# Dummy TensorE matmuls between the interleaved threshold steps of the sparsemax attention loop

A Trainium2 kernel in raw Bass, reviewed for correctness before it was run.

## The reference

~~~python
import numpy as np
import jax
import jax.numpy as jnp
def _softmax(x, axis=-1):
    return jax.nn.softmax(x, axis=axis)
def _gelu(x):
    return jax.nn.gelu(x, approximate=True)
def _silu(x):
    return jax.nn.silu(x)
def _sigmoid(x):
    return jax.nn.sigmoid(x)
def _layernorm(x, axis=-1, eps=1e-05):
    m = jnp.mean(x, axis=axis, keepdims=True)
    v = jnp.var(x, axis=axis, keepdims=True)
    return (x - m) / jnp.sqrt(v + eps)
def _scatter_add(tgt, idx, src, axis=0):
    return tgt.at[idx].add(src)
def _segment_sum(src, seg, n):
    return jax.ops.segment_sum(src, seg, n)
kernel_name = 'mk_flamingo_gated_d1_seqx_r4_e34afb'
def setup_inputs(seed: int=0):
    np.random.seed(seed)
    _w = jnp.asarray
    def _rec_inputs():
        import jax
        import jax.numpy as jnp
        _rk = jax.random.key(seed)
        x = -0.0002928 + 1 * jax.random.normal(jax.random.fold_in(_rk, 1), (2, 1024, 256), jnp.float32)
        _lenS = 1024 - jax.random.randint(jax.random.fold_in(_rk, 7), (2,), 0, max(1, 1024 // 4) + 1, jnp.int32)
        _lenS2 = 77 - jax.random.randint(jax.random.fold_in(_rk, 8), (2,), 0, max(1, 77 // 4) + 1, jnp.int32)
        _ctx_1024P = jax.random.normal(jax.random.fold_in(_rk, 11), (2, 16, 256), jnp.float32)
        _ctx_1024c = jax.random.dirichlet(jax.random.fold_in(_rk, 511), 0.3 * jnp.ones((16,), jnp.float32), (2, 77))
        _ctx_1024t = jnp.einsum('bsk,bkd->bsd', _ctx_1024c, _ctx_1024P)
        _ctx_1024t = _ctx_1024t * jax.lax.rsqrt(jnp.mean(jnp.square(_ctx_1024t)) + 1e-12) * 0.953939
        ctx_1024 = -1.39393e-06 + 0.999914 * (_ctx_1024t + 0.3 * jax.random.normal(jax.random.fold_in(_rk, 611), (2, 77, 256), jnp.float32))
        _g = jax.random.normal(jax.random.fold_in(_rk, 9001), (2, 1), jnp.float32)
        _g = jnp.sign(_g) * jnp.maximum(jnp.abs(_g), 1.0) + (_g == 0) * 1.0
        g_xattn = _g[0]
        g_ffn = _g[1]
        return (x, ctx_1024, g_xattn, g_ffn)
    x, ctx_1024, g_xattn, g_ffn = _rec_inputs()
    def _L0_xattn_setup():
        import jax, jax.numpy as jnp
        import numpy as np
        D_MODEL = 256
        N_HEADS = 16
        HEAD_DIM = D_MODEL // N_HEADS
        def sparsemax(x):
            x = x - jnp.max(x, axis=-1, keepdims=True)
            zs = -jnp.sort(-x, axis=-1)
            L = x.shape[-1]
            rho = jnp.arange(1, L + 1, dtype=x.dtype)
            cssv = jnp.cumsum(zs, axis=-1) - 1.0
            support = zs > cssv / rho
            k = jnp.maximum(jnp.sum(support, axis=-1, keepdims=True), 1)
            tau = jnp.take_along_axis(cssv, k - 1, axis=-1) / k.astype(x.dtype)
            return jnp.clip(x - tau, 0.0)
        def _split_heads(x):
            B, L, _ = x.shape
            return x.reshape(B, L, N_HEADS, HEAD_DIM).transpose(0, 2, 1, 3)
        key = jax.random.key(seed)
        ks = jax.random.split(key, 11)
        B, L = (2, 512)
        s = 0.02
        inp = {'q': jax.random.normal(ks[0], (B, L, D_MODEL), jnp.float32), 'k': jax.random.normal(ks[1], (B, L, D_MODEL), jnp.float32), 'v': jax.random.normal(ks[2], (B, L, D_MODEL), jnp.float32), 'Wq': jax.random.normal(ks[3], (D_MODEL, D_MODEL), jnp.float32) * s, 'bq': jnp.zeros((D_MODEL,), jnp.float32), 'Wk': jax.random.normal(ks[4], (D_MODEL, D_MODEL), jnp.float32) * s, 'bk': jnp.zeros((D_MODEL,), jnp.float32), 'Wv': jax.random.normal(ks[5], (D_MODEL, D_MODEL), jnp.float32) * s, 'bv': jnp.zeros((D_MODEL,), jnp.float32), 'Wo': jax.random.normal(ks[6], (D_MODEL, D_MODEL), jnp.float32) * s, 'bo': jnp.zeros((D_MODEL,), jnp.float32)}
        return inp
    _L0_xattn_all = _L0_xattn_setup()
    _L0_xattn_in = {k: v for k, v in _L0_xattn_all.items() if k in ('Wq', 'bq', 'Wk', 'bk', 'Wv', 'bv', 'Wo', 'bo')}
    del _L0_xattn_all
    def _L0_ffn_setup():
        import math
        import jax, jax.numpy as jnp
        import numpy as np
        NUM_EXPERTS = 8
        CAPACITY_FACTOR = 1.5
        key = jax.random.key(seed)
        ks = jax.random.split(key, 4)
        B, T, D, F, E = (4, 512, 256, 1024, NUM_EXPERTS)
        scale = 0.02
        return {'x': jax.random.normal(ks[0], (B, T, D), dtype=jnp.float32), 'router_w': jax.random.normal(ks[1], (E, D), dtype=jnp.float32) * scale, 'w1': jax.random.normal(ks[2], (E, D, F), dtype=jnp.float32) * scale, 'b1': jnp.zeros((E, F), dtype=jnp.float32), 'w2': jax.random.normal(ks[3], (E, F, D), dtype=jnp.float32) * scale, 'b2': jnp.zeros((E, D), dtype=jnp.float32)}
    _L0_ffn_all = _L0_ffn_setup()
    _L0_ffn_in = {k: v for k, v in _L0_ffn_all.items() if k in ('router_w', 'w1', 'b1', 'w2', 'b2')}
    del _L0_ffn_all
    return {'x': x, 'ctx_1024': ctx_1024, 'g_xattn': g_xattn, 'g_ffn': g_ffn, 'L0_xattn_Wq': _L0_xattn_in['Wq'], 'L0_xattn_bq': _L0_xattn_in['bq'], 'L0_xattn_Wk': _L0_xattn_in['Wk'], 'L0_xattn_bk': _L0_xattn_in['bk'], 'L0_xattn_Wv': _L0_xattn_in['Wv'], 'L0_xattn_bv': _L0_xattn_in['bv'], 'L0_xattn_Wo': _L0_xattn_in['Wo'], 'L0_xattn_bo': _L0_xattn_in['bo'], 'L0_ffn_router_w': _L0_ffn_in['router_w'], 'L0_ffn_w1': _L0_ffn_in['w1'], 'L0_ffn_b1': _L0_ffn_in['b1'], 'L0_ffn_w2': _L0_ffn_in['w2'], 'L0_ffn_b2': _L0_ffn_in['b2']}
def reference(x, ctx_1024, g_xattn, g_ffn, L0_xattn_Wq, L0_xattn_bq, L0_xattn_Wk, L0_xattn_bk, L0_xattn_Wv, L0_xattn_bv, L0_xattn_Wo, L0_xattn_bo, L0_ffn_router_w, L0_ffn_w1, L0_ffn_b1, L0_ffn_w2, L0_ffn_b2):
    import jax
    import jax.numpy as jnp
    def _L0_xattn_ref(q, k, v, Wq, bq, Wk, bk, Wv, bv, Wo, bo):
        import jax, jax.numpy as jnp
        import numpy as np
        D_MODEL = 256
        N_HEADS = 16
        HEAD_DIM = D_MODEL // N_HEADS
        def sparsemax(x):
            x = x - jnp.max(x, axis=-1, keepdims=True)
            zs = -jnp.sort(-x, axis=-1)
            L = x.shape[-1]
            rho = jnp.arange(1, L + 1, dtype=x.dtype)
            cssv = jnp.cumsum(zs, axis=-1) - 1.0
            support = zs > cssv / rho
            k = jnp.maximum(jnp.sum(support, axis=-1, keepdims=True), 1)
            tau = jnp.take_along_axis(cssv, k - 1, axis=-1) / k.astype(x.dtype)
            return jnp.clip(x - tau, 0.0)
        def _split_heads(x):
            B, L, _ = x.shape
            return x.reshape(B, L, N_HEADS, HEAD_DIM).transpose(0, 2, 1, 3)
        qh = _split_heads(q @ Wq + bq)
        kh = _split_heads(k @ Wk + bk)
        vh = _split_heads(v @ Wv + bv)
        scale = HEAD_DIM ** (-0.5)
        scores = jnp.einsum('bhqd,bhkd->bhqk', qh, kh) * scale
        attn = sparsemax(scores)
        out = jnp.einsum('bhqk,bhkd->bhqd', attn, vh)
        B, L = (q.shape[0], q.shape[1])
        out = out.transpose(0, 2, 1, 3).reshape(B, L, D_MODEL)
        return out @ Wo + bo
    def _L0_ffn_ref(x, router_w, w1, b1, w2, b2):
        import math
        import jax, jax.numpy as jnp
        import numpy as np
        NUM_EXPERTS = 8
        CAPACITY_FACTOR = 1.5
        B, T, D = x.shape
        E = router_w.shape[0]
        N = B * T
        C = max(math.ceil(CAPACITY_FACTOR * N / E), 1)
        x_flat = x.reshape(N, D)
        logits = x_flat @ router_w.T
        probs = jax.nn.softmax(logits, axis=-1)
        chosen_e = jnp.argmax(probs, axis=-1)
        chosen_p = jnp.max(probs, axis=-1)
        onehot = jax.nn.one_hot(chosen_e, E, dtype=jnp.float32)
        pos = jnp.take_along_axis(jnp.cumsum(onehot, axis=0), chosen_e[:, None], axis=1)[:, 0] - 1.0
        pos = pos.astype(jnp.int32)
        kept = pos < C
        pos_c = jnp.clip(pos, 0, C - 1)
        buf = jnp.zeros((E, C, D), dtype=x.dtype).at[chosen_e, pos_c].add(x_flat * kept[:, None].astype(x.dtype))
        h = jax.nn.gelu(jnp.einsum('ecd,edf->ecf', buf, w1) + b1[:, None, :], approximate=False)
        eo = jnp.einsum('ecf,efd->ecd', h, w2) + b2[:, None, :]
        y = eo[chosen_e, pos_c] * (chosen_p * kept.astype(x.dtype))[:, None]
        return y.reshape(B, T, D)
    x = x + jnp.tanh(g_xattn[0]) * _L0_xattn_ref(_layernorm(x, axis=-1), ctx_1024, ctx_1024, L0_xattn_Wq, L0_xattn_bq, L0_xattn_Wk, L0_xattn_bk, L0_xattn_Wv, L0_xattn_bv, L0_xattn_Wo, L0_xattn_bo)
    x = x + jnp.tanh(g_ffn[0]) * _L0_ffn_ref(_layernorm(x, axis=-1), L0_ffn_router_w, L0_ffn_w1, L0_ffn_b1, L0_ffn_w2, L0_ffn_b2)
    return x
_drawn_inputs = setup_inputs
def setup_inputs(seed=0):
    import zlib
    import numpy as np
    out = dict(_drawn_inputs(seed))
    spreads = {'L0_xattn_bq': (0.0, 0.595),
     'L0_xattn_bk': (0.0, 0.8),
     'L0_xattn_bv': (0.0, 0.311),
     'L0_xattn_bo': (0.0, 0.1),
     'L0_ffn_b1': (0.0, 0.8),
     'L0_ffn_b2': (0.0, 0.413)}
    factors = {'L0_ffn_w1': 2.711}
    for name, (base, spread) in spreads.items():
        noise = np.random.default_rng([zlib.crc32(name.encode()), seed]).standard_normal(out[name].shape)
        drawn = base * np.exp(spread * noise) if base else spread * noise
        out[name] = jnp.asarray(drawn.astype(out[name].dtype))
    for name, factor in factors.items():
        out[name] = (out[name] * factor).astype(out[name].dtype)
    return out
~~~

## The kernel before

This version passed the check below.

Parts that the change does not touch are left out, as marked.

~~~python
from contextlib import ExitStack
import numpy as np
import concourse.bass as bass
from concourse import mybir
ALU = mybir.AluOpType
ACT = mybir.ActivationFunctionType
F32 = mybir.dt.float32
BF16 = mybir.dt.bfloat16
FP16 = mybir.dt.float16
I32 = mybir.dt.int32
U32 = mybir.dt.uint32
AX_X = mybir.AxisListType.X
P = 128
B = 2
T = 1024
N = B * T
D = 256
DH = D // P
H = 16
HD = D // H
HH = H // DH
L = 77
E = 8
F = 1024
FT = F // P
CAP = -(-3 * N // (2 * E))
CT = CAP // P
NCH = N // P
CB = T // P
KT = -(-HH * L // P)
KW = KT * P
W = DH * KW
NT = DH * KT
EPS = 1e-5
PIECES = ((0, 4), (4, NT))
COARSE = 4
FINE = 2
GENERAL = 32
LIMIT = 1e-10
GUESS = (0.0497, -0.1, 0.22)
C_ID = 0
C_TRI = C_ID + P
C_ONE = C_TRI + P
C_HEAD = C_ONE + P
C_IND = C_HEAD + HH
C_IOTA = C_IND + NT * H
C_REV = C_IOTA + E
C_BASE = C_REV + E
C_ROW = C_BASE + E
C_ALL = C_ROW + 1
# ... lines 51 to 80 left out
def flamingo_layer(nc, x_d, ctx_d, gx_d, gf_d, wq_d, bq_d, wk_d, bk_d, wv_d, bv_d, wo_d, bo_d,
                   rw_d, w1_d, b1_d, w2_d, b2_d, cst_d, sel_d, neg_d, out_d):
    with ExitStack() as ctx:
        def sb(name, shape, dt=F32):
            return ctx.enter_context(nc.sbuf_tensor(name, shape, dt))
        def psum(name, shape, dt=F32):
            return ctx.enter_context(nc.psum_tensor(name, shape, dt))
        def sem(name):
            return ctx.enter_context(nc.semaphore(name))
# ... lines 90 to 125 left out
        KB = sb("KB", [P, B, W])
        VB = sb("VB", [P, B, NT, P])
# ... lines 128 to 170 left out
        buf_d = nc.dram_tensor("dispatch_rows", [E * CAP + P, D], F32).ap()
        eo_d = nc.dram_tensor("expert_rows", [E * CAP, D], F32).ap()
        S = [psum(f"S{s}", [P, 3 * 512]) for s in range(B)]
        X = [psum(f"X{s}", [P, 512]) for s in range(B)]
        XT = [X[s][0:2 * H, 64:128].bitcast(BF16) for s in range(B)]
# ... lines 176 to 575 left out
                        dve.wait_ge(q.sum[s], q.SM * (i + 1))
                        nc.vector.tensor_scalar(step[:, s, :], X[s][:, 0:H], -1.0, None, ALU.add).then_inc(q.res[s], 1)
                    for s in range(B):
                        c = i + CB * s
                        dve.wait_ge(q.x1[s], i + 2)
                        nc.vector.bn_stats(stats[:, bass.ds(c, 1), :].squeeze(1), x1[:, bass.ds(c, 1), :].squeeze(1)).then_inc(q.st, 1)
                    for s in range(B):
                        dve.wait_ge(q.res[s], i + 2)
                        link(nc.vector.tensor_tensor(rest[:, s, :], step[:, s, :], step[:, s, :], ALU.mult))
                        link(nc.vector.tensor_tensor(off[:, s, :], off[:, s, :], rest[:, s, :], ALU.max))
                    assert q.general or link.n + before == per_chunk
                dve.wait_ge(q.st, NCH)
            dve.wait_ge(s_zero, 32)
            attend(first)
            link(nc.vector.tensor_reduce(out=flag[:, 0:1], in_=off[:].rearrange("p b h -> p (b h)"), axis=AX_X, op=ALU.max))
            nc.vector.tensor_scalar(flag[:, 1:2], flag[:, 0:1], LIMIT, None, ALU.is_gt).then_inc(s_flp, 1)
            dve.wait_ge(s_fls, 1)
            nc.vector.tensor_scalar(flagi[:], X[0][0:1, 0:1], 1.0, None, ALU.min).then_inc(s_flag, 1)
            with unless_converged(dve):
                attend(general)
            norm_scales()
            dve.wait_ge(s_sd, 2)
            link(nc.vector.reciprocal(rs[:], sd[:]))
            def norm(i, s):
                c = i + CB * s
                dve.wait_ge(s_n2t[s], i + 1)
                dve.wait_ge(s_n2p[s], i + 1)
                nc.vector.tensor_scalar(xn[:, s:s + 1, :], x1[:, bass.ds(c, 1), :], mv[:, bass.ds(c, 1), 0:1].squeeze(2),
                                        rs[:, bass.ds(c, 1)], ALU.subtract, ALU.mult).then_inc(s_n2[s], 1)
            def logits(i, s):
                dve.wait_ge(s_lgp[s], i + 1)
                nc.vector.tensor_copy(lg[:, bass.ds(i + CB * s, 1), :], S[s][:, 0:E].unsqueeze(1)).then_inc(s_lgc[s], 1)
            for s in range(B):
                norm(0, s)
            with dve.Fori(0, CB - 1) as i:
                for s in range(B):
                    norm(i + 1, s)
                    logits(i, s)
            for s in range(B):
                logits(CB - 1, s)
            for s in range(B):
                dve.wait_ge(s_lgc[s], CB + 1)
            wide = lambda ap: ap.unsqueeze(2).to_broadcast([P, NCH, E])
            each = lambda c: cst[:, c:c + E].unsqueeze(1).to_broadcast([P, NCH, E])
            link(nc.vector.tensor_reduce(out=lmax[:], in_=lg[:], axis=AX_X, op=ALU.max))
            nc.vector.tensor_tensor(t3[:], lg[:], wide(lmax[:]), ALU.subtract).then_inc(s_sh, 1)
            link(nc.vector.tensor_tensor(oh[:], lg[:], wide(lmax[:]), ALU.is_equal))
            link(nc.vector.tensor_tensor(oh[:], oh[:], each(C_REV), ALU.mult))
            link(nc.vector.tensor_reduce(out=t2[:], in_=oh[:], axis=AX_X, op=ALU.max))
            link(nc.vector.tensor_tensor(oh[:], wide(t2[:]), each(C_REV), ALU.is_equal))
            nc.vector.tensor_copy(ohb[:], oh[:]).then_inc(s_ohb, 1)
            dve.wait_ge(s_ex, 1)
            link(nc.vector.tensor_reduce(out=t2[:], in_=t3[:], axis=AX_X, op=ALU.add))
            link(nc.vector.reciprocal(gate[:], t2[:]))
            link(nc.vector.tensor_scalar(gate[:], gate[:], tg[:, 1:2], None, ALU.mult))
            link(nc.vector.tensor_tensor(t3[:], oh[:], each(C_BASE), ALU.mult))
            link(nc.vector.tensor_reduce(out=base[:], in_=t3[:], axis=AX_X, op=ALU.add))
            dve.wait_ge(s_pos, 1)
            link(nc.vector.tensor_tensor(t3[:], X[0][:, 0:NCH * E].rearrange("p (c e) -> p c e", e=E), oh[:], ALU.mult))
            link(nc.vector.tensor_reduce(out=pos[:], in_=t3[:], axis=AX_X, op=ALU.add))
            link(nc.vector.tensor_scalar(kept[:], pos[:], float(CAP), None, ALU.is_lt))
            link(nc.vector.tensor_tensor(gate[:], gate[:], kept[:], ALU.mult))
            link(nc.vector.tensor_tensor(dstf[:], base[:], pos[:], ALU.add))
            link(nc.vector.tensor_scalar(dstf[:], dstf[:], cst[:, C_ROW:C_ROW + 1], None, ALU.subtract))
            link(nc.vector.tensor_tensor(dstf[:], dstf[:], kept[:], ALU.mult))
            link(nc.vector.tensor_scalar(dsti[:], dstf[:], cst[:, C_ROW:C_ROW + 1], None, ALU.add))
            link(nc.vector.tensor_scalar(pos[:], pos[:], float(CAP - 1), None, ALU.min))
            nc.vector.tensor_tensor(srci[:], base[:], pos[:], ALU.add).then_inc(s_idx, 1)
            with dve.Fori(0, E // 2) as i:
                for s in range(2):
                    e = 2 * i + s
                    dve.wait_ge(s_bt, e + 1)
                    for k in range(DH):
                        nc.vector.tensor_copy(bufT[:, s, k, :], X[k][:, 0:CAP]).then_inc(s_btc, 1)
                    dve.wait_ge(s_b2[s], 16 * i + 16)
                    dve.wait_ge(s_eod[s], 16 * (i + 1))
                    for t in range(CT):
                        dve.wait_ge(s_eo, CT * e + t + 1)
                        nc.vector.tensor_tensor(eo[:, s, t, :], S[1][:, 512 * t:512 * t + D], b2b[:, s, :], ALU.add).then_inc(s_eoc, 1)
            for k in range(4):
                dve.wait_ge(s_yg[k], 64)
                for c in range(4 * k, 4 * k + 4):
                    nc.vector.scalar_tensor_tensor(x1[:, c, :], yg[:, c, :], gate[:, c:c + 1], x1[:, c, :],
                                                   ALU.mult, ALU.add).then_inc(s_fin, 1)
        @block.tensor
        def _(pe):
            mm = nc.tensor.matmul
            def acc(out, lhsT, rhs, first):
                return mm(out, lhsT, rhs, start=first, stop=True, skip_group_check=True)
            for s in range(B):
                pe.sem_inc(s_xt[s], 1)
                pe.sem_inc(s_n2t[s], 1)
            pe.wait_ge(s_cst, 16)
            pe.wait_ge(s_ctx, 16)
            for b in range(B):
                for k in range(DH):
                    n = b * DH + k
                    last = nc.tensor.transpose(X[1][:, n * L:(n + 1) * L], cx[:, b, k * P:(k + 1) * P], ident[0:L, 0:L])
            last.then_inc(s_cxT, 1)
            pe.wait_ge(s_small, 16 * 8)
            nc.tensor.transpose(X[0][:, 0:4], rows[0:4, :], ident[0:4, 0:4])
            for k in range(DH):
                nc.tensor.transpose(X[0][:, 8 + k * E:8 + (k + 1) * E], rw[:, k * P:(k + 1) * P], ident[0:E, 0:E])
            nc.tensor.transpose(X[0][:, 64:64 + E * FT], b1r[:], ident[0:E * FT, 0:E * FT]).then_inc(s_smT, 1)
            pe.wait_ge(s_cxc, 1)
            pe.wait_ge(s_wk, 16)
            for n in range(B * DH):
                b, g = divmod(n, DH)
                for k in range(DH):
                    last = mm(S[0][:, n * P:n * P + L], wk[:, k, g * P:(g + 1) * P], cxT[:, b, k, :], start=k == 0, stop=k == DH - 1)
            last.then_inc(s_kp, 1)
            pe.wait_ge(s_w, 48)
            for b in range(B):
                out = S[1][0:L, b * D:(b + 1) * D]
                for k in range(DH):
                    mm(out, cxT[:, b, k, :], wv[:, k, :], start=k == 0, stop=False)
                last = mm(out, ones_row[:, 0:L], bvr[:], start=False, stop=True)
            last.then_inc(s_vp, 1)
            pe.wait_ge(s_kc, 1)
            pe.wait_ge(s_vs, 1)
            pe.wait_ge(s_sel, 16)
            for g in range(DH):
                for t in range(KT):
                    last = mm(S[g][:, t * D:(t + 1) * D].rearrange("p (b c) -> p b c", b=B), sel[:, t * P:(t + 1) * P],
                              vs[:, :, g * P:(g + 1) * P], start=True, stop=True)
                last.then_inc(s_sp, 1)
            pe.wait_ge(s_smc, 1)
            pe.wait_ge(s_vc, 1)
            def turn_input(i, s):
                pe.wait_ge(s_xn[s], i + 1)
                for k in range(DH):
                    last = nc.tensor.transpose(X[s][:, k * P:(k + 1) * P], xn[:, s, k * P:(k + 1) * P], ident)
                last.then_inc(s_xt[s], 1)
            def queries(i, s):
                pe.wait_ge(s_xc[s], i + 1)
                pe.wait_ge(s_qc[s], i + 1)
                for g in range(DH):
                    for k in range(DH):
                        last = mm(S[s][:, g * P:(g + 1) * P], wq[:, k, g * P:(g + 1) * P], xnT[:, s, k, :],
                                  start=k == 0, stop=k == DH - 1)
                last.then_inc(s_qp[s], 1)
            for s in range(B):
                turn_input(0, s)
            with pe.Fori(0, CB - 1) as i:
                for s in range(B):
                    queries(i, s)
                    turn_input(i + 1, s)
            for s in range(B):
                queries(CB - 1, s)
            for s in range(B):
                pe.wait_ge(s_qc[s], CB + 1)
            def attend(q):
                def scores(i, s):
                    pe.wait_ge(q.relu[s], q.SC * (i + 1))
                    pe.wait_ge(q.x1[s], i + 1)
                    for a, b in PIECES:
                        for t in range(a, b):
                            last = acc(S[s][:, t * P:(t + 1) * P], KB[:, s, t * P:(t + 1) * P],
                                       qT[:, t // KT, bass.ds(i * P + T * s, P)], t % 4 == 0)
                        last.then_inc(q.score[s], 1)
                def add(out, s, part, ind, n, first=False):
                    for t in range(*PIECES[n]):
                        last = acc(out, part[:, s, t * P:(t + 1) * P], ind[:, t, :], first and t == 0)
                    return last
                def sums(i, s, k):
                    if q.general or k == 0:
                        pe.wait_ge(q.res[s], i + 1)
                    for n in range(2):
                        pe.wait_ge(q.relu[s], q.SC * (i + 1) + 2 * k + n + 1)
                        last = add(X[s][:, 0:H], s, r16, indb, n, n == 0)
                        if q.masked(k):
                            pe.wait_ge(q.mask[s], q.MK * i + q.masks(k) + n + 1)
                            last = add(X[s][:, H:2 * H], s, msk, indb, n)
                        if q.fine(k):
                            last = add(X[s][:, 0:H], s, rlo, indh, n)
                    last.then_inc(q.sum[s], 1)
                def result_sums(i, s):
                    pe.wait_ge(q.fin[s], 2 * i + 2)
                    for n in range(2):
                        add(X[s][:, 0:H], s, r16, indb, n, n == 0)
                        last = add(X[s][:, 0:H], s, rlo, indh, n)
                    last.then_inc(q.sum[s], 1)
                def turn(i, s, k):
                    pe.wait_ge(q.step[s], q.steps * i + k + 1)
                    nc.tensor.transpose(XT[s][0:q.rows(k), :], parts[:, s, 0:q.rows(k)], identb[:]).then_inc(q.stT[s], 1)
                def move(i, s, k):
                    neg = negb if q.fine(k) else nega
                    pe.wait_ge(q.stc[s], q.steps * i + k + 1)
                    for a, b in PIECES:
                        for t in range(a, b):
                            last = acc(S[s][:, t * P:(t + 1) * P], neg[:, t * P:(t + 1) * P], partsT[:, s, :], False)
                        last.then_inc(q.score[s], 1)
                def keep_warm(s, n):
                    for _ in range(n):
                        mm(X[s][:, 128:512], identb[:], negb[:, 0:512 - 128], start=True, stop=True)
                with pe.Fori(0, CB) as i:
                    for s in range(B):
                        scores(i, s)
                    def step(k):
                        sums(i, 0, k)
                        keep_warm(1, 0)
                        turn(i, 0, k)
                        sums(i, 1, k)
                        move(i, 0, k)
                        keep_warm(0, 0)
                        turn(i, 1, k)
                        move(i, 1, k)
                    q.loop(pe, step)
                    for s in range(B):
                        pe.wait_ge(q.relu[s], q.SC * (i + 2))
                        for t in range(NT):
                            g = t // KT
                            last = acc(S[s][:, 512 + g * P:512 + (g + 1) * P], VB[:, s, t, :], r32[:, s, t * P:(t + 1) * P], t == 0)
                        last.then_inc(q.o[s], 1)
                    for s in range(B):
                        result_sums(i, s)
                    for s in range(B):
                        pe.wait_ge(q.oc[s], i + 1)
                        for g in range(DH):
                            last = mm(S[s][:, 1024:1024 + D], oT[:, s, g, :], wo[:, g, :], start=g == 0, stop=g == DH - 1)
                        last.then_inc(q.y[s], 1)
                for s in range(B):
                    pe.wait_ge(q.x1[s], CB + 1)
                    pe.wait_ge(q.res[s], CB + 1)
            attend(first)
            pe.wait_ge(s_flp, 1)
            mm(X[0][:, 0:1], cst[:, C_ONE:C_ONE + P], flag[:, 1:2], start=True, stop=True).then_inc(s_fls, 1)
            with unless_converged(pe):
                attend(general)
            def turn_normed(i, s):
                pe.wait_ge(s_n2[s], i + 1)
                for k in range(DH):
                    last = nc.tensor.transpose(X[s][:, k * P:(k + 1) * P], xn[:, s, k * P:(k + 1) * P], ident)
                last.then_inc(s_n2t[s], 1)
            def logits(i, s):
                pe.wait_ge(s_n2c[s], i + 1)
                pe.wait_ge(s_lgc[s], i + 1)
                for k in range(DH):
                    last = mm(S[s][:, 0:E], xnT[:, s, k, :], rwT[:, k, :], start=k == 0, stop=k == DH - 1)
                last.then_inc(s_lgp[s], 1)
            for s in range(B):
                turn_normed(0, s)
            with pe.Fori(0, CB - 1) as i:
                for s in range(B):
                    logits(i, s)
                    turn_normed(i + 1, s)
            for s in range(B):
                logits(CB - 1, s)
            pe.wait_ge(s_ohb, 1)
            for s in range(B):
                pe.wait_ge(s_lgc[s], CB + 1)
            acc(X[0][:, 0:NCH * E], trib[:], ohb[:].rearrange("p c e -> p (c e)"), True)
            for c in range(1, NCH):
                last = acc(X[0][:, c * E:NCH * E].rearrange("p (c e) -> p c e", e=E), onesb[:],
                           ohb[:, c - 1:c, :].to_broadcast([P, NCH - c, E]), False)
            last.then_inc(s_pos, 1)
            pe.wait_ge(s_idx, 1)
            def turn_rows(i, s):
                pe.wait_ge(s_buf[s], 16 * i + 16)
                pe.wait_ge(s_btc, DH * (2 * i + s + 1))
                for k in range(DH):
                    for t in range(CT):
                        last = nc.tensor.transpose(X[k][:, t * P:(t + 1) * P], bufr[:, s, t, k * P:(k + 1) * P], ident)
                last.then_inc(s_bt, 1)
            def up(i, s, f):
                e = 2 * i + s
                if f == 0:
                    pe.wait_ge(s_w1[s], 16 * i + 16)
                    pe.wait_ge(s_btc, DH * (e + 2))
                if f >= 2:
                    pe.wait_ge(s_ge, FT * (e + 1) + f - 1)
                else:
                    pe.wait_ge(s_ge, FT * (e + 1))
                for k in range(DH):
                    last = mm(S[0][:, (f % 2) * 512:(f % 2) * 512 + CAP], w1[:, s, k, f * P:(f + 1) * P], bufT[:, s, k, :],
                              start=k == 0, stop=k == DH - 1)
                last.then_inc(s_h, 1)
            def down(i, s, f):
                e = 2 * i + s
                if f == 0:
                    pe.wait_ge(s_w2[s], 16 * i + 16)
                    pe.wait_ge(s_eoc, CT * (e + 1))
                pe.wait_ge(s_ge, FT * (e + 1) + f + 1)
                for t in range(CT):
                    last = mm(S[1][:, 512 * t:512 * t + D], hT[:, f, t * P:(t + 1) * P], w2[:, s, f, :],
                              start=f == 0, stop=f == FT - 1)
                    if f == FT - 1:
                        last.then_inc(s_eo, 1)
            def expert(i, s, more):
                up(i, s, 0)
                for f in range(1, FT):
                    up(i, s, f)
                    down(i, s, f - 1)
                if more:
                    turn_rows(i + s, 1 - s)
                down(i, s, FT - 1)
            turn_rows(0, 0)
            with pe.Fori(0, E // 2 - 1) as i:
                for s in range(2):
                    expert(i, s, True)
            expert(E // 2 - 1, 0, True)
            expert(E // 2 - 1, 1, False)
_INPUTS = {
    "x": "x", "ctx_1024": "ctx", "g_xattn": "gx", "g_ffn": "gf",
    "L0_xattn_Wq": "wq", "L0_xattn_bq": "bq", "L0_xattn_Wk": "wk", "L0_xattn_bk": "bk",
    "L0_xattn_Wv": "wv", "L0_xattn_bv": "bv", "L0_xattn_Wo": "wo", "L0_xattn_bo": "bo",
    "L0_ffn_router_w": "rw", "L0_ffn_w1": "w1", "L0_ffn_b1": "b1", "L0_ffn_w2": "w2", "L0_ffn_b2": "b2",
}
def kernel(**inputs):
    import concourse.bacc as bacc
    from concourse.bass_utils import run_bass_kernel_spmd
    nc = bacc.Bacc("TRN2", target_bir_lowering=False, num_devices=1)
    arrays, args = {}, []
    for name, short in _INPUTS.items():
        a = np.ascontiguousarray(inputs[name])
        if name == "x":
            a = a.reshape(N, D)
        arrays[f"{short}_dram"] = a
    for name, a in constants().items():
        arrays[f"{name}_dram"] = a
    for name, a in arrays.items():
        args.append(nc.dram_tensor(name, a.shape, mybir.dt.from_np(a.dtype), kind="ExternalInput").ap())
    args.append(nc.dram_tensor("out_dram", (N, D), F32, kind="ExternalOutput").ap())
    flamingo_layer(nc, *args)
    r = run_bass_kernel_spmd(nc, [arrays], core_ids=[0])
    return r.results[0]["out_dram"].reshape(B, T, D)
~~~

## The change

The attention loop alternates two query slots, and TensorE idles while other engines turn one slot's sums into a threshold step. The change gives the existing `keep_warm` helper non-zero counts: three throwaway matmuls after slot 0's sums and two after slot 0's move. This keeps the array busy so that its clock is not throttled. Results go to columns 128 to 511 of the other slot's `X` bank, which nothing reads.

~~~diff
--- before.py
+++ after.py
@@ -772,13 +772,13 @@
                     for s in range(B):
                         scores(i, s)
                     def step(k):
                         sums(i, 0, k)
-                        keep_warm(1, 0)
+                        keep_warm(1, 3)
                         turn(i, 0, k)
                         sums(i, 1, k)
                         move(i, 0, k)
-                        keep_warm(0, 0)
+                        keep_warm(0, 2)
                         turn(i, 1, k)
                         move(i, 1, k)
                     q.loop(pe, step)
                     for s in range(B):
~~~

## The check

The check is the build for the chip, then a run in the instruction-level simulator with its race detector on. The run must end, and the outputs must be finite and agree with the reference within bounds. The ways it can end:

A. it passes
B. a data race: two accesses to the same memory (SBUF, PSUM or DRAM) that nothing orders, a PSUM bank conflict among them
C. a semaphore race: a wait that different increments can meet, or an increment or clear that is not ordered with a wait and can change what the wait sees
D. deadlock or hang: instructions wait on each other for ever, whether the build finds the cycle, the simulator stops, or the run times out
E. NaN or inf turns up in an output or on the way
F. wrong values: finite, but they differ from the reference by more than the check allows
G. a read of memory that was never written or still holds another tile's data, or an access out of bounds
H. the build refuses the kernel: no space, an operand or instruction that the hardware rules do not allow, or a check of the builder such as low-precision accumulation
I. the chip stops the program with an error

## The review, before the run

**What now executes.** `mm(X[s][:, 128:512], identb[:], negb[:, 0:512 - 128], start=True, stop=True)` now runs five times per step. Both counts were zero, so this matmul was never traced in the version that passed.

**Bytes.** `X[s]` is `[P, 512]` fp32, exactly one PSUM bank. Sums use columns 0:16, mask sums 16:32 and `XT` 64:128. The dummy output, 128:512, is 384 columns, stays inside the bank and overlaps none of them. Its values are never read in this phase.

**Accumulation bits.** `start=True` clears the written bits of the whole bank, as the Trainium skill's PSUM page says. That is harmful only in the middle of a group. `keep_warm(1, 3)` comes before `sums(i, 1, k)`, whose first matmul starts afresh. `keep_warm(0, 2)` comes after slot 0's group is closed, and the next user of `X[0]` is `sums` or `result_sums`, both of which start afresh. The transpose does not accumulate. Safe.

**Semaphores.** The dummies neither wait nor increment, so no count changes. No new deadlock or ambiguous wait.

**Bank X[0], `keep_warm(0, 2)`.** `move(i, 0, k)` has just waited for `q.stc[0]`. The copy of `XT[0]` is therefore done, and so are the sum reads that fed `q.step[0]`. Ordered, provided that no hidden code reads the sums after signalling the step.

**Bank X[1], `keep_warm(1, 3)`, k ≥ 1.** `move(i, 1, k - 1)` waited for `q.stc[1]`. Ordered in the same way.

**Bank X[1], `keep_warm(1, 3)`, k = 0, i ≥ 1.** This is the place that deserves the least trust.
- The previous chunk ended with `result_sums(i - 1, 1)` into `X[1]`.
- VectorE reads that with `tensor_scalar(step[:, s, :], X[s][:, 0:H], ...).then_inc(q.res[s], 1)`.
- The matching TensorE wait, `pe.wait_ge(q.res[s], i + 1)` for s = 1, sits inside `sums(i, 1, 0)`. That is after the dummies.
- `sums(i, 0, 0)` waits only for `q.res[0]`, and VectorE issues slot 0's read before slot 1's.

The other waits passed before that point are `q.oc`, `q.relu`, `q.x1` and `q.score`-driven work.
- `q.x1` does not visibly cover the read: the residual reads stand directly in front of VectorE's own wait on `q.x1`, so the increment comes from earlier VectorE code or from another engine.
- `q.relu[0]` for step 0 follows the fresh scores. It would cover the read if VectorE made that relu, or if the engine that made it had waited for the read.
- A mask wait would cover it only if step 0 is masked, and if VectorE writes the mask or the engine that writes it had waited for the read. The `GUESS` constants suggest an unmasked first step.

So TensorE writes bank `X[1]` with nothing visible ordering it after VectorE's read of that bank. The bytes are disjoint, but the skill's PSUM page makes the unit of conflict bank × quadrant, and both accesses span all four quadrants. In time the read probably finishes a microsecond or more earlier, so only a detector that works from orderings at bank granularity would object. The rest of the kernel respects banks strictly: `PIECES` splits at tile 4, which is column 512, and `up` alternates banks.

**First trip.** At i = 0 of the first pass the last earlier `X[1]` readers are the input transposes' copies, covered by `s_xc` in `queries`. Safe.

**Shapes and dtypes.** The contraction needs `negb` to have 128 partitions like `identb`; its declaration is not shown. `move` uses all rows of `negb`, so whatever rows it has are initialised. If `negb` had only 2H = 32 rows, the build would refuse the matmul. 384 columns fit one bank.

**Numerics.** No result depends on the dummies.

Closing the gap would need `q.res[1] >= i + 1` to be waited for before the first dummy of a chunk.

Chances: A 40%, B 45%, C 1%, D 1%, E 1%, F 2%, G 2%, H 7%, I 1%.
Forecast: B.

## The result

The version failed with a data race.

~~~text
PsumBankConflict: PSUM bank conflict (core 0): PE WRITE(X1) and the earlier DVE READ(X1) both use PSUM bank 7, partitions 0-31, and nothing orders them: the earlier instruction is DVE instruction #173 and engine PE is only synchronized with DVE instructions through #172. Two engines may not access one 2048-byte PSUM bank within the same 32-partition quadrant at the same time, reads included and whether or not their bytes overlap (here partitions 0-127 on DVE and 0-127 on PE): the bank is one single-ported RAM per partition and the hardware does not arbitrate. On trn2 the NEFF runs to completion and NRT reports TRAINIUM_NC_ERROR_TYPE_PSUM_COLLISION (NRT_EXEC_COMPLETED_WITH_ERR, code 1004), a colliding read can return corrupted data and a colliding Activation or DVE write is mostly dropped; measured for every pairing of a PE write, an Activation read or write and a DVE read or write in one block, clean across quadrants and across banks. Order the two with a semaphore wait, or put them on different banks. (neuron-cc's scheduler fences such pairs, in a pass concourse does not run; Tile serializes the accesses to each PSUM bank.)
Prior Instruction I-1122 : DVE TensorScalarPtr wait:S[a_sum1]>=R[DVE_tmp_1117] out=[dt.float32@step_set+16:[[32, 128], [1, 16]]] in=[dt.float32@X1_set:[[512, 128], [1, 16]], -1] op0=AluOpType.add reverse0=False op1=AluOpType.bypass reverse1=False apply_transpose=False is_tensor_scalar_addr=False is_scalar_tensor_tensor=False is_tensor_tensor_scan=False negate_second_output=False  update:S[a_res1]++1
Current Instruction I-1748 :  PE Matmult out=[dt.float32@X1_set+128:[[512, 128], [1, 384]]] in=[dt.bfloat16@negb_set:[[1280, 128], [1, 384]], dt.bfloat16@identb_set:[[128, 128], [1, 128]]] start_tensor_calc=True stop_tensor_calc=True tile_size=(128, 128) tile_position=(0, 0) 
~~~

## The repair

A later version passed the same check. Against the failing version:

~~~diff
--- before.py
+++ after.py
@@ -722,30 +722,29 @@
                     turn_input(i + 1, s)
             for s in range(B):
                 queries(CB - 1, s)
             for s in range(B):
                 pe.wait_ge(s_qc[s], CB + 1)
             def attend(q):
                 def scores(i, s):
                     pe.wait_ge(q.relu[s], q.SC * (i + 1))
                     pe.wait_ge(q.x1[s], i + 1)
+                    pe.wait_ge(q.res[s], i + 1)
                     for a, b in PIECES:
                         for t in range(a, b):
                             last = acc(S[s][:, t * P:(t + 1) * P], KB[:, s, t * P:(t + 1) * P],
                                        qT[:, t // KT, bass.ds(i * P + T * s, P)], t % 4 == 0)
                         last.then_inc(q.score[s], 1)
                 def add(out, s, part, ind, n, first=False):
                     for t in range(*PIECES[n]):
                         last = acc(out, part[:, s, t * P:(t + 1) * P], ind[:, t, :], first and t == 0)
                     return last
                 def sums(i, s, k):
-                    if q.general or k == 0:
-                        pe.wait_ge(q.res[s], i + 1)
                     for n in range(2):
                         pe.wait_ge(q.relu[s], q.SC * (i + 1) + 2 * k + n + 1)
                         last = add(X[s][:, 0:H], s, r16, indb, n, n == 0)
                         if q.masked(k):
                             pe.wait_ge(q.mask[s], q.MK * i + q.masks(k) + n + 1)
                             last = add(X[s][:, H:2 * H], s, msk, indb, n)
                         if q.fine(k):
                             last = add(X[s][:, 0:H], s, rlo, indh, n)
                     last.then_inc(q.sum[s], 1)
@@ -767,19 +766,19 @@
                         last.then_inc(q.score[s], 1)
                 def keep_warm(s, n):
                     for _ in range(n):
                         mm(X[s][:, 128:512], identb[:], negb[:, 0:512 - 128], start=True, stop=True)
                 with pe.Fori(0, CB) as i:
                     for s in range(B):
                         scores(i, s)
                     def step(k):
                         sums(i, 0, k)
-                        keep_warm(1, 3)
+                        keep_warm(1, 2)
                         turn(i, 0, k)
                         sums(i, 1, k)
                         move(i, 0, k)
                         keep_warm(0, 2)
                         turn(i, 1, k)
                         move(i, 1, k)
                     q.loop(pe, step)
                     for s in range(B):
                         pe.wait_ge(q.relu[s], q.SC * (i + 2))
~~~

## Which parts matter

Each of these was run through the same check:

- only the part of the repair at lines 731 to 731 (from `for a, b in PIECES:`) of the failing version: passed the check
- only the part of the repair at lines 741 to 742 (from `if q.general or k == 0:`) of the failing version: failed with a data race, as before
- only the part of the repair at lines 776 to 776 (from `keep_warm(1, 3)`) of the failing version: failed with a data race, as before

## Why

**The fault.** `keep_warm(1, 3)` makes TensorE write slot 1's bank, `X[1]`, before TensorE has waited for VectorE's last read of that bank in the previous chunk. The missing order is between these two instructions:

- The read is `nc.vector.tensor_scalar(step[:, s, :], X[s][:, 0:H], -1.0, None, ALU.add).then_inc(q.res[s], 1)` with s = 1. The message shows it as `TensorScalarPtr`, with input `X1_set` (16 columns), output `step_set+16`, a wait on `a_sum1` and an increment of `a_res1`.
- The write is `mm(X[s][:, 128:512], ...)`. The message shows a PE `Matmult` to `X1_set+128`, 384 columns, reading `negb` and `identb`. That is the body of `keep_warm` with s = 1.

**Order of events.** At the end of a chunk, `result_sums(i, 1)` fills `X[1]` and increments `q.sum[1]`. VectorE then reads `X[1]` and increments `q.res[1]`.

In the next chunk TensorE issues the scores and then `sums(i, 0, 0)`, whose wait with s = 0 is only for `q.res[0]`. It then issues the dummies into `X[1]`. The wait for `q.res[1]` comes later in code order, inside `sums(i, 1, 0)`.

VectorE issues the slot 0 residual read just before the slot 1 read. The message says that PE is synchronized "only" through DVE #172 while the read is #173. That agrees with #172 being the slot 0 read, reached through `q.res[0]`. The identification is an inference; the message does not name #172.

The bytes do not overlap: columns 0:16 against 128:512. The message states that this does not help, because bank and 32-partition quadrant are the unit. In the version before, both counts were zero. The first write to `X[1]` in a chunk was then the one in `sums(i, 1, 0)`, after its own wait.

**The repair.** The new line `pe.wait_ge(q.res[s], i + 1)` in `scores` removes the fault. Run alone, with three dummies still in place, it passed.

`scores` runs for both slots before the first step, so every write to either `X` bank in the chunk now follows the residual reads of the previous one. The count is right. VectorE itself waits for `i + 2` after its increment in trip i, so the value starts at 1, and `i + 1` on TensorE means that trip i − 1's read is done. This is a real semaphore order, not a way to quiet the check. No cycle is visible: the increment waits for `q.sum[s]`, which comes from `result_sums`, issued by TensorE before the new wait, and the run with this line ended.

**The other parts.**
- Dropping `if q.general or k == 0: pe.wait_ge(q.res[s], i + 1)` from `sums` failed alone. It is tidying: once `scores` holds the same wait for the same value, the later one adds nothing.
- Going from three dummies to two failed alone. A single dummy is already an unordered write, so the number does not matter.

`keep_warm(0, 2)` was present in the passing runs and needs no repair. `move(i, 0, k)` has waited for `q.stc[0]` before it.

**Not settled.** The message does not say in which trip the pair was found. How far apart the two accesses are in time is not shown. A narrower cure, waiting for `q.res[1]` just before `keep_warm(1, ...)`, is not run.

## On a chip

It could do harm if the two accesses met in time: the tool message and the Trainium skill's PSUM page both say that a TensorE write and a VectorE read in one bank and quadrant raise a collision error (status 1004) and that the read can return wrong data. Here the read feeds `step` and, through `off`, the convergence flag. Whether they would meet depends on how late VectorE runs, and nothing shown settles that.

## The review in hindsight

The forecast and the cause were right. The step that decided it was placing the slot 1 wait in code order: it "sits inside `sums(i, 1, 0)`. That is after the dummies", combined with taking bank × quadrant rather than bytes as the unit of conflict. The proposed cure, waiting for `q.res[1]` before the first dummy of a chunk, asks for the same order that the repair adds.

Three flaws are real. The review lists `q.oc` among the waits already passed but never says why it does not cover the read. It also lists "`q.score`-driven work", although in the printed code TensorE only increments `q.score` and never waits on it. And "In time the read probably finishes a microsecond or more earlier" rests on nothing shown. It served to play the fault down, beside a 40% chance of passing, although an ordering argument does not need it.

## What to carry to other kernels

When dummy or filler matmuls are added, treat each one as a real write to its whole PSUM bank in every quadrant it touches, even if its columns are unused. Find the last access of that bank by another engine, read or write, including the one at the end of the previous loop trip, and check that the writing engine has waited for it before the filler in code order. Check also that another engine's next access waits for the filler, and that no accumulation group is open in the bank whose written bits the filler would clear. A wait that reaches only an earlier instruction, as the one for slot 0's read does here, or one that stands a few lines later, does not count. Using fewer fillers does not mend a missing order.
